# A change to a kernel

A Trainium2 kernel in raw Bass. Each change is traced through the code before it is run; then its result is given, and at the end why.

## The inputs

From the reference program:

~~~python
kernel_name = 'mk_adaln_d1_jaxref_r4_b4c9d0'
~~~

The reference program's inputs, by name, type and shape:

~~~text
L0_attn_x: float32 [1, 4096, 256]
L0_attn_Wq: float32 [256, 256]
L0_attn_bq: float32 [256]
L0_attn_Wk: float32 [256, 256]
L0_attn_bk: float32 [256]
L0_attn_Wv: float32 [256, 256]
L0_attn_bv: float32 [256]
L0_attn_Wo: float32 [256, 256]
L0_attn_bo: float32 [256]
L0_ffn_gate_w: float32 [256, 8]
L0_ffn_gate_b: float32 [8]
L0_ffn_W1: float32 [8, 256, 1024]
L0_ffn_b1: float32 [8, 1024]
L0_ffn_W2: float32 [8, 1024, 256]
L0_ffn_b2: float32 [8, 256]
L0_c: float32 [1, 256]
L0_wmod: float32 [256, 1536]
~~~

## The kernel

This version passes the check below. Parts that the changes do not touch are left out, as marked.

~~~python
from contextlib import ExitStack
import concourse.bass as bass
from concourse import mybir
ALU = mybir.AluOpType
ACT = mybir.ActivationFunctionType
AX = mybir.AxisListType
F32 = mybir.dt.float32
F32R = mybir.dt.float32r
BF16 = mybir.dt.bfloat16
U32 = mybir.dt.uint32
I32 = mybir.dt.int32
P = 128
S = 4096
D = 256
KD = D // P
H = 16
HD = D // H
GH = 4
G = H // GH
NT = S // P
C = 512
NC = S // C
CB = C // P
TERMS = 6
ROWS = TERMS * HD
STACK = ROWS + 3
PARTS = 3 * HD
E = 8
FF = 1024 // P
TILES = (2 * S + E * (P - 1)) // P
# ... lines 31 to 39 left out
LOADS = 4
K_TERM = [0, 0, 0, 1, 1, 2]
Q_TERM = [0, 1, 2, 0, 1, 0]
# ... lines 43 to 51 left out
def load_stack(eng, to, parts, order, heads, tokens, done, rows=STACK):
    for row, of, n in stack_runs(order, rows):
        eng.dma_start(to[row:row + n], parts[of:of + n, heads, tokens]).then_inc(done, 16)
class Tally:
    def __init__(self, sem, base=0):
        self.sem, self.base, self.n = sem, base, 0
# ... lines 58 to 62 left out
def attention_inputs(nc, dram, keep):
    with ExitStack() as ctx:
        def sb(name, shape, dt):
            return ctx.enter_context(nc.sbuf_tensor(name, shape, dt))
        def psum(name, shape, dt):
            return ctx.enter_context(nc.psum_tensor(name, shape, dt))
        def sem(name):
            return ctx.enter_context(nc.semaphore(name))
        ident, gates, v, mod_cols = keep["ident"], keep["gates"], keep["v"], keep["mod_cols"]
# ... lines 72 to 116 left out
        x_in = [sem(f"x_in_{n}") for n in range(LOADS)]
# ... lines 118 to 130 left out
        turned = sem("turned")
# ... lines 132 to 198 left out
        def _(act):
# ... lines 200 to 213 left out
            nc.scalar.copy(mod_raw[:], ps_turn[:, 0, 0:8]).then_inc(act_step, 1)
            nc.scalar.copy(gate_raw[:], ps_k[:, 0, :].rearrange("p (a d) -> p a d", a=2)).then_inc(act_step, 1)
            act.wait_ge(var_ready, 1)
            nc.scalar.activation(std[:], var[:], ACT.Sqrt, bias=eps[:, 0:1]).then_inc(std_ready, 1)
# ... lines 218 to 220 left out
            def normalise(c):
                u = c % 2
                if c >= 2:
                    act.wait_ge(turned, c - 1)
                for j in range(CB):
                    t = c * CB + j
                    nc.scalar.activation(xn[:, u, j, :], x[:, t, :], ACT.Identity, scale=rstd[:, t:t + 1],
                                         bias=shift[:, t:t + 1]).then_inc(xn_ready, 1)
            def modulate(c):
                u = c % 2
                if c >= 2:
                    act.wait_ge(v_ready, c - 1)
                act.wait_ge(turned, c + 1)
                for k in range(KD):
                    nc.scalar.activation(hT_high[:, u, k, :], ps_turn[:, k, :], ACT.Identity,
                                         scale=mod_cols[:, 2 + k:3 + k],
                                         bias=mod_cols[:, k:k + 1]).then_inc(high_ready, 1)
                for k in range(KD):
                    nc.scalar.activation(hT[:, u, k, :], ps_turn[:, k, :], ACT.Identity,
                                         scale=mod_cols[:, 2 + k:3 + k],
                                         bias=mod_cols[:, k:k + 1]).then_inc(h_ready, 1)
            def keep_one(c, n, full, ps, scale, bias):
# ... lines 243 to 245 left out
                for m in range(KD):
                    nc.scalar.activation(full[:, m, :], ps[:, m, :], ACT.Identity, scale=scale,
                                         bias=bias[:, m:m + 1]).then_inc(kq_kept, 1)
# ... lines 249 to 259 left out
        def _(pe):
# ... lines 261 to 276 left out
            def turn(c):
# ... lines 278 to 285 left out
                last.then_inc(turned, 1)
            def project(c, n_out, w_high, w_low, ps):
# ... lines 288 to 291 left out
                for m in range(KD):
                    cols = slice(m * P, (m + 1) * P)
# ... lines 294 to 318 left out
        def _(dve):
# ... lines 320 to 326 left out
            nc.vector.tensor_tensor(silu[:, 3, :], silu[:, 2, :], ccol[:], ALU.mult).then_inc(silu_ready, 1)
            dve.wait_ge(silu_ready, 1)
            dve.wait_ge(pool_step, 2)
            for k in range(KD):
                nc.vector.tensor_scalar(silu_rows[:, k, :], ones[:], silu[:, 3, k:k + 1], None,
                                        ALU.mult).then_inc(rows_ready, 1)
            for n in range(LOADS):
                dve.wait_ge(x_in[n], 16)
                with dve.Fori(n * NT // LOADS, (n + 1) * NT // LOADS) as t:
                    nc.vector.bn_stats(stats[:, bass.ds(t, 1), :].rearrange("p a s -> p (a s)"),
                                       x[:, bass.ds(t, 1), :].rearrange("p a d -> p (a d)")).then_inc(stats_ready, 1)
# ... lines 338 to 345 left out
            nc.vector.scalar_tensor_tensor(out=var[:], in0=dev2[:], scalar=0.25, in1=m2d[:], op0=ALU.mult,
                                           op1=ALU.add).then_inc(var_ready, 1)
# ... lines 348 to 350 left out
            nc.vector.scalar_tensor_tensor(out=shift[:], in0=mean2[:], scalar=-0.5, in1=rstd[:], op0=ALU.mult,
                                           op1=ALU.mult).then_inc(norm_ready, 1)
# ... lines 353 to 364 left out
            nc.vector.scalar_tensor_tensor(out=gates[:], in0=gate_sign[:], scalar=-1.0, in1=gate_size[:],
                                           op0=ALU.add, op1=ALU.mult).then_inc(cols_ready, 1)
            dve.wait_ge(w_in, 16 * 6)
            def split(c, n, full, parts, kept):
                u = c % 2
                dve.wait_ge(kq_kept, (2 * c + n + 1) * KD)
                if c >= 2:
                    dve.wait_ge(kept[u], 16 * (c // 2))
# ... lines 373 to 378 left out
                nc.vector.tensor_tensor(parts[:, u, 2], full[:], parts[:, u, 1],
                                        ALU.subtract).then_inc(parts_ready, 1)
            def split_low(c):
# ... lines 382 to 385 left out
                nc.vector.tensor_tensor(hT_low[:, 0], hT[:, u], hT_high[:, u], ALU.subtract).then_inc(low_ready, 1)
            rows = bv_rows[:].rearrange("p (h d) -> p h d", h=H)
            split_low(0)
            for c in range(NC):
# ... lines 390 to 394 left out
                nc.vector.tensor_tensor(v[:, c * CB:(c + 1) * CB, :, 0:HD],
                                        ps_v[:].rearrange("p j (h d) -> p j h d", h=H),
                                        rows.unsqueeze(1).to_broadcast([P, CB, H, HD]),
                                        ALU.add).then_inc(v_kept, 1)
# ... lines 399 to 404 left out
def score_shifts(nc, dram, keep):
    with ExitStack() as ctx:
        def sb(name, shape, dt):
            return ctx.enter_context(nc.sbuf_tensor(name, shape, dt))
        def psum(name, shape, dt):
            return ctx.enter_context(nc.psum_tensor(name, shape, dt))
        def sem(name):
            return ctx.enter_context(nc.semaphore(name))
        ident = keep["ident"]
# ... lines 414 to 418 left out
        SETS = H * NT // P
# ... lines 420 to 435 left out
        rest = sb("sh_rest", [P, SETS, P], F32)
# ... lines 437 to 453 left out
        turned = sem("sh_turned")
# ... lines 455 to 457 left out
        def load(eng, n, name):
            for part in range(TOKEN_PARTS):
                for m in range(KD):
                    of = dram[name][0:HD, m * HH:(m + 1) * HH, part * W:(part + 1) * W]
                    eng.dma_start(high[n][:, m, part * W:(part + 1) * W], of.rearrange("d h s -> h d s")
                                  ).then_inc(high_in[n][part], 16)
# ... lines 464 to 496 left out
        def _(pe):
# ... lines 498 to 518 left out
            nc.tensor.transpose(ps_small[0:H, 0:P], longest[:], ident[:]).then_inc(small_ready, 1)
# ... lines 520 to 526 left out
            ins.then_inc(turned, 1)
            pe.wait_ge(shift_ready, 2)
            nc.tensor.transpose(ps_small[0:1, 2 * P:3 * P], widest[:], ident[:]).then_inc(small_ready, 1)
        @block.vector
        def _(dve):
            dve.wait_ge(high_in[0][0], 16 * KD)
            dve.wait_ge(pool_step, 4)
            for m in range(KD):
                nc.vector.tensor_tensor(first_keys[:, m],
                                        high[0][:, m, 0:FIRST_KEYS].unsqueeze(1).to_broadcast([P, HH, FIRST_KEYS]),
                                        own[:].unsqueeze(2).to_broadcast([P, HH, FIRST_KEYS]),
                                        ALU.mult).then_inc(keys_ready, 1)
# ... lines 539 to 551 left out
            nc.vector.scalar_tensor_tensor(out=bound2[:], in0=ps_norm[1][:], scalar=SLACK * SLACK,
                                           in1=longest[:].unsqueeze(2).to_broadcast([P, H, NT]),
                                           op0=ALU.mult, op1=ALU.mult).then_inc(bound2_ready, 1)
# ... lines 555 to 559 left out
            nc.vector.tensor_scalar(shift[:], width[:], -1.0, None, ALU.mult).then_inc(shift_ready, 1)
# ... lines 561 to 565 left out
            dve.wait_ge(turned, 1)
# ... lines 567 to 570 left out
            nc.vector.tensor_copy(parts[:, 1], rest[:]).then_inc(parts_ready, 1)
            dve.wait_ge(parts_ready, 2)
            nc.vector.tensor_tensor(parts[:, 2], rest[:], parts[:, 1], ALU.subtract).then_inc(parts_ready, 1)
# ... lines 574 to 581 left out
def row_maxima(nc, dram, keep):
    with ExitStack() as ctx:
        def sb(name, shape, dt):
            return ctx.enter_context(nc.sbuf_tensor(name, shape, dt))
        def psum(name, shape, dt):
            return ctx.enter_context(nc.psum_tensor(name, shape, dt))
        def sem(name):
            return ctx.enter_context(nc.semaphore(name))
        ident, ident_bf, mask = keep["ident"], keep["ident_bf"], keep["mask_qk"]
# ... lines 591 to 593 left out
        Q_IN = 16 * len(stack_runs(Q_TERM, ROWS))
        CUT = 5
        k_rows = sb("mx_k_rows", [ROWS, GH, S], BF16)
        q_rows = sb("mx_q_rows", [ROWS, GH, C], BF16)
# ... lines 598 to 605 left out
        q_in = sem("mx_q_in")
        scored = sem("mx_scored")
        reduced = sem("mx_reduced")
        joined = sem("mx_joined")
        turned = sem("mx_turned")
# ... lines 611 to 621 left out
        def _(sp):
            sp.sem_inc(stored, 16)
            needed = sp.value_load(keep["too_wide"][0:1, 0:1], min_val=0, max_val=1)
            with sp.If(needed > 0):
                with sp.Fori(0, G) as g:
                    with sp.Fori(0, NC) as tile:
                        r = g * NC + tile
                        sp.wait_ge(turned, r + 1)
# ... lines 630 to 635 left out
                            to = dram["q_parts"][PARTS + part, bass.ds(g * GH, GH), bass.ds(tile * C, C)]
# ... lines 637 to 640 left out
        def _(pe):
            pe.sem_inc(turned, 1)
            needed = pe.value_load(keep["too_wide"][0:1, 0:1], min_val=0, max_val=1)
            with pe.If(needed > 0):
                with pe.Fori(0, G) as g:
                    def tile_scores(tile, last):
                        base = pe.snap(g * GROUP_UNITS + units_before(tile))
                        r = g * NC + tile
                        pe.wait_ge(q_in, r * Q_IN + Q_IN)
                        pe.wait_ge(k_in, r * K_IN + K_IN)
                        unit = 0
                        for h in range(GH):
                            for j in range(CB):
# ... lines 654 to 663 left out
                                ins.then_inc(scored, 1)
                                unit += 1
                        if not last:
                            for h in range(GH):
# ... lines 668 to 671 left out
                                nc.tensor.matmul(out, ident_bf[:], mask[:], start=False, stop=True).then_inc(scored, 1)
                                unit += 1
                        if not isinstance(tile, int) or tile > 0:
                            with pe.Fori(0, tile) as kc:
                                for u in range(U):
                                    pe.wait_ge(reduced, base + kc * U + (unit + u + 1))
                                    h, j = u // CB, u % CB
                                    nc.tensor.matmul(ps[:, (unit + u) % BANKS, :], q_rows[:, h, j * P:(j + 1) * P],
                                                     k_rows[:, h, bass.ds(kc * C, C)], start=True,
                                                     stop=True).then_inc(scored, 1)
                        pe.wait_ge(joined, g * GROUP_JOINS + joins_before(tile) + tile * 2 + (0 if last else 2))
                        pe.wait_ge(cut, r * CUT + 1)
                        nc.tensor.transpose(ps_turn[:, 0:P], best[:], ident[:]).then_inc(turned, 1)
                    over_tiles(pe, tile_scores)
        @block.vector
        def _(dve):
# ... lines 688 to 690 left out
            with dve.If(needed > 0):
                with dve.Fori(0, G) as g:
                    def tile_maxima(tile, last):
# ... lines 694 to 696 left out
                        dve.wait_ge(turned, r + 1)
                        unit = 0
                        for h in range(GH):
                            for j in range(CB):
                                dve.wait_ge(scored, base + (unit + 1))
# ... lines 702 to 705 left out
                        if not last:
                            for h in range(GH):
                                dve.wait_ge(scored, base + (unit + 1))
# ... lines 709 to 714 left out
                        if not isinstance(tile, int) or tile > 0:
                            with dve.Fori(0, tile) as kc:
                                dve.wait_ge(joined, joins + kc * 2 + (0 if last else 2))
                                for u in range(U):
                                    dve.wait_ge(scored, base + kc * U + (unit + u + 1))
# ... lines 720 to 723 left out
                        dve.wait_ge(turned, r + 2)
# ... lines 725 to 737 left out
def attention(nc, dram, keep):
    with ExitStack() as ctx:
        def sb(name, shape, dt):
            return ctx.enter_context(nc.sbuf_tensor(name, shape, dt))
        def psum(name, shape, dt):
            return ctx.enter_context(nc.psum_tensor(name, shape, dt))
        def sem(name):
            return ctx.enter_context(nc.semaphore(name))
        ident, v, mixed = (keep[n] for n in ("ident", "v", "mixed"))
        CT = 32
        BANKS = 3
        WIDE = BANKS * C
        RING = 6
        LAG = 3
        TILE_COUNT = G * NC
# ... lines 753 to 759 stand in the diff
        warm = sb("at_warm", [P, 1], F32)
        zeros = sb("at_zeros", [P, CT], F32)
        ps_s = psum("at_scores", [P, 2, WIDE], F32)
# ... lines 763 to 769 stand in the diff
        q_there = sem("at_q_there")
        pv_done = sem("at_pv_done")
        masked = sem("at_masked")
        out_read = sem("at_out_read")
        turned = sem("at_turned")
        inverted = sem("at_inverted")
        normed = sem("at_normed")
        def tile_steps(tile):
            steps = []
            edges = [j for j in (2, 4, 3) if tile * CB + j < NT]
            column = 0
            for j in edges:
                width = C - (j - 1) * P
                steps.append([tile * CB + j, C - width, 0 if j == 2 else 1, 0 if j == 2 else column, width])
                column += 0 if j == 2 else GH * width
            for n, kb in enumerate([tile * CB + 1] + [b for b in range(tile * CB + 1)]):
                steps.append([kb, 0, 2, n * GH * C, C])
            return steps
# ... lines 788 to 793 left out
        def chunk_base(g, tile):
            return g * group_chunks + sum(chunks_of[:tile])
# ... lines 796 to 807 left out
        def edge_runs(tile, n):
            runs = []
            for i, step in enumerate(tiles[tile]):
# ... lines 811 to 817 left out
                    + sum(masks_of[tile][:n + 1]))
        block = ctx.enter_context(nc.Block())
        @block.sync
        def _(sp):
            def load_keys(g):
                half = g % 2
                load_stack(sp, k_rows[:, half * GH * S:(half + 1) * GH * S].rearrange("r (h s) -> r h s", h=GH),
# ... lines 825 to 846 stand in the diff
                    while done < width:
                        at = column + done
                        part = min(width - done, C - at % C)
                        q = q_at + h * C + first + done
                        k = k_at + h * S + kb * P
                        for b in range(0, P, CT):
                            ins = nc.tensor.matmul(ps_s[b:b + CT, c % 2, at:at + part], k_rows[:, k + b:k + b + CT],
                                                   q_rows[:, q:q + part], start=True, stop=True)
                        done += part
                ins.then_inc(scored, 1)
            def product(g, tile, i):
# ... lines 858 to 862 left out
                if kb > tile * CB:
                    pe.wait_ge(masked, masks_upto(g, tile, place(step, GH - 1)[0]))
# ... lines 865 to 871 left out
            def transposes(r):
# ... lines 873 to 877 left out
                ins.then_inc(turned, 1)
# ... lines 879 to 883 left out
            def products(upto):
                while pv[0] < G:
                    g, tile, i = pv
                    if chunk_base(g, tile) + place(tiles[tile][i], GH - 1)[0] >= upto:
# ... lines 888 to 890 left out
                    if pv[2] == len(tiles[tile]):
                        pv[1:] = [tile + 1, 0]
                        if tile + 1 == NC:
                            pv[0:2] = [g + 1, 0]
            turn = 0
            for c, (g, tile, n) in enumerate(order):
# ... lines 897 to 903 stand in the diff
                    turn += 1
                products(c - LAG + 1)
            for upto in range(len(order) - LAG + 1, len(order) + 1):
                pe.wait_ge(exped, upto + 1)
                products(upto)
            transposes(turn)
        @block.gpsimd
        def _(pool):
            for c, (g, tile, n) in enumerate(order):
                for k, (column, spacing, count) in enumerate(edge_runs(tile, n)):
# ... lines 914 to 925 left out
        def _(act):
            nc.scalar.activation(warm[:], ident[:, 0:1], ACT.Exp).then_inc(exped, 1)
            for c, (g, tile, n) in enumerate(order):
                act.wait_ge(scored, c + 1)
# ... lines 930 to 937 left out
        def _(dve):
# ... lines 939 to 941 left out
            for r in range(TILE_COUNT):
                g, tile = r // NC, r % NC
                dve.wait_ge(pv_done, step_base(g, tile) + len(tiles[tile]))
                if r > 0:
                    dve.wait_ge(turned, r)
                nc.vector.tensor_copy(out_T[:], ps_o[:]).then_inc(out_read, 1)
                dve.wait_ge(turned, r + 1)
# ... lines 949 to 952 left out
                nc.vector.tensor_tensor(to.rearrange("p j (h d) -> p j h d", h=GH), heads[:, :, :, 0:HD],
                                        inv[:].unsqueeze(3).to_broadcast([P, CB, GH, HD]),
                                        ALU.mult).then_inc(normed, 1)
def route(nc, dram, keep):
    with ExitStack() as ctx:
        def sb(name, shape, dt):
            return ctx.enter_context(nc.sbuf_tensor(name, shape, dt))
        def psum(name, shape, dt):
            return ctx.enter_context(nc.psum_tensor(name, shape, dt))
        def sem(name):
            return ctx.enter_context(nc.semaphore(name))
        ident, gates, mod_cols, mixed = (keep[n] for n in ("ident", "gates", "mod_cols", "mixed"))
# ... lines 965 to 988 left out
        both = sb("rt_both", [P, CB, E], BF16)
# ... lines 990 to 1011 left out
        owner = sb("rt_owner", [P, TILES + 1], F32)
# ... lines 1013 to 1019 left out
        x_in = [sem(f"rt_x_in_{u}") for u in range(2)]
# ... lines 1021 to 1035 left out
        x_turned = sem("rt_x_turned")
        h_kept = sem("rt_h_kept")
        scored = sem("rt_scored")
# ... lines 1039 to 1048 left out
        ends_ready = sem("rt_ends_ready")
        ends_cleared = sem("rt_ends_cleared")
        bias_ready = sem("rt_bias_ready")
        x_v = dram["x"].rearrange("a (t p) d -> p (a t) d", p=P)
        block = ctx.enter_context(nc.Block())
        def pairs(eng, body, begin, end):
            with eng.Fori(begin, end) as it:
# ... lines 1056 to 1062 stand in the diff
        def _(sp):
            def store_sum(c):
                chunk = bass.ds(c * CB, CB)
                sp.dma_start(sum_v[:, chunk, :], mixed[:, chunk, :]).then_inc(x_stored, 16)
            def load(c, u, it):
                chunk = bass.ds(c * CB, CB)
                sp.wait_ge(m_turned, c + 1)
                sp.dma_start(m_now[:, u], mixed[:, chunk, :]).then_inc(m_in[u], 16)
                sp.wait_ge(sum_ready, c + 1)
# ... lines 1072 to 1081 stand in the diff
                             dram["W2"][e].rearrange("e (f p) d -> p (e f) d", p=P)
                             ).then_inc(keep["weights_in"], 16)
            def load_more(c, u, it):
                load(c, u, it)
                load_w2(c)
            for u in range(2):
                load_more(u, u, 0)
            pairs(sp, load_more, 1, PAIRS // 2)
            pairs(sp, load, PAIRS // 2, PAIRS)
            sp.dma_start(keep["b2"][:], dram["b2"].rearrange("(a e) d -> a e d", a=1).partition_broadcast(P)
                         ).then_inc(keep["weights_in"], 16)
# ... lines 1093 to 1095 left out
            sp.dma_start(dram["sums"][S:S + P, :], zeros[:, 0:D]).then_inc(x_stored, 16)
            sp.wait_ge(ends_ready, 1)
            for e in range(E):
                end = sp.value_load(end_int[0:1, e:e + 1], min_val=e * QROWS, max_val=e * QROWS + S)
                sp.dma_start(dram["queue"][bass.ds(end, P), :], zeros[:]).then_inc(ends_cleared, 16)
# ... lines 1101 to 1106 left out
        def _(pool):
# ... lines 1108 to 1127 left out
            nc.gpsimd.tensor_tensor(bo_gated[:], bo_gated[:], gates[:, 0, :], ALU.mult).then_inc(pool_step, 1)
            pool.wait_ge(pool_step, 11)
            def add_bias(c, u, it):
                pool.wait_ge(x_in[u], it * 16 + 16)
                nc.gpsimd.tensor_tensor(x_now[:, u], x_now[:, u],
                                        bo_gated[:].unsqueeze(1).to_broadcast([P, CB, D]),
                                        ALU.add).then_inc(x_biased, 1)
# ... lines 1135 to 1153 left out
        def _(pe):
            pe.wait_ge(w_in, 16 * 5)
            nc.tensor.transpose(ps_t[:, 0, 0:E * FF], b1_rows[:], ident[0:E * FF, 0:E * FF]).then_inc(b1_turned, 1)
# ... lines 1157 to 1159 left out
            pe.sem_inc(scored, 1)
            pe.wait_ge(pool_step, 11)
            def project(c, u, it):
                pe.wait_ge(m_in[u], it * 16 + 16)
# ... lines 1164 to 1176 left out
            def score_chunk(c, u):
# ... lines 1178 to 1183 left out
                ins.then_inc(x_turned, 1)
# ... lines 1185 to 1190 left out
                ins.then_inc(scored, 1)
# ... lines 1192 to 1215 left out
        def _(act):
# ... lines 1217 to 1222 left out
            act.dma_start(b1_rows[:], dram["b1"].rearrange("e (f p) -> (e f) p", p=P)).then_inc(w_in, 16)
            act.wait_ge(b1_turned, 1)
            nc.scalar.copy(keep["b1"][:], ps_t[:, 0, 0:E * FF]).then_inc(bias_ready, 1)
# ... lines 1226 to 1232 left out
            def keep_turned(c):
                act.wait_ge(m_turned, c + 3)
                act.wait_ge(projected, c + 1)
                nc.scalar.copy(aT[:], ps_a[:]).then_inc(a_kept, 1)
            def normalise(c, u, it):
                act.wait_ge(var_ready, c + 1)
                nc.scalar.activation(std[:], mean_var[:, :, 1], ACT.Sqrt, bias=eps[:, 0:1]).then_inc(std_ready, 1)
                act.wait_ge(norm_ready, c + 1)
                if not isinstance(it, int) or it > 0:
                    act.wait_ge(scattered[u], it * SCATTERS)
                for j in range(CB):
                    nc.scalar.activation(xs[:, u, j, 0:D], mixed[:, bass.ds(c * CB + j, 1), :].rearrange("p a d -> p (a d)"),
                                         ACT.Identity, scale=rstd[:, j:j + 1],
                                         bias=shift[:, j:j + 1]).then_inc(xs_ready, 1)
                act.wait_ge(x_turned, c + 1)
                act.wait_ge(scored, c + 1)
                for k in range(KD):
                    ins = nc.scalar.activation(hT[:, k, :], ps_t[:, k, :], ACT.Identity,
                                               scale=mod_cols[:, 6 + k:7 + k], bias=mod_cols[:, 4 + k:5 + k])
# ... lines 1252 to 1263 left out
        def _(dve):
# ... lines 1265 to 1272 left out
            def sum_chunk(c, u):
                step = Tally(dve_step, c * STEPS + first)
                dve.wait_ge(projected, c + 2)
                nc.vector.tensor_tensor(gated[:], ps_o[:], gates[:, 0, :].unsqueeze(1).to_broadcast([P, CB, D]),
                                        ALU.mult).then_inc(o_read, 1)
# ... lines 1278 to 1280 left out
                nc.vector.tensor_tensor(chunk, gated[:], x_now[:, u], ALU.add).then_inc(sum_ready, 1)
# ... lines 1282 to 1296 left out
                nc.vector.scalar_tensor_tensor(out=shift[:], in0=mean_var[:, :, 0], scalar=-1.0, in1=rstd[:],
                                               op0=ALU.mult, op1=ALU.mult).then_inc(norm_ready, 1)
                assert step.n == STEPS
            def route_chunk(c, u):
# ... lines 1301 to 1305 left out
                dve.wait_ge(scored, c + 2)
                nc.vector.tensor_tensor(score[:], ps_g[:, 0:CB * E].rearrange("p (j e) -> p j e", e=E),
                                        gate_b[:].unsqueeze(1).to_broadcast([P, CB, E]),
                                        ALU.add).then_inc(score_kept, 1)
# ... lines 1310 to 1385 left out
            step.inc(nc.vector.tensor_scalar(keep["owner"][:], owner[0:1, :], -1.0, None, ALU.add))
            step.inc(nc.vector.tensor_scalar(keep["owner_of"][:], owner[:], -1.0 - E, None, ALU.add))
            step.inc(nc.vector.tensor_tensor(begun[0:1], begun[0:1],
                                             offset_step[:].unsqueeze(1).to_broadcast([1, TILES + 1, E]), ALU.mult))
            step.wait(dve)
            step.inc(nc.vector.tensor_reduce(row[:], begun[0:1], AX.X, ALU.add))
            step.wait(dve)
            step.inc(nc.vector.scalar_tensor_tensor(out=row[:], in0=tile_no[0:1, :], scalar=float(P), in1=row[:],
                                                    op0=ALU.mult, op1=ALU.subtract))
            step.wait(dve)
            step.inc(nc.vector.tensor_scalar(keep["row_of_tile"][:], row[:], queue_end[0:1, E - 1:E], None, ALU.min))
            step.wait(dve)
def experts(nc, dram, keep):
    with ExitStack() as ctx:
        def sb(name, shape, dt):
            return ctx.enter_context(nc.sbuf_tensor(name, shape, dt))
        def psum(name, shape, dt):
# ... lines 1403 to 1410 stand in the diff
        sign = sb("ex_sign", [P, 1], F32)
        padding = sb("ex_padding", [P, 1], F32)
        lead = sb("ex_lead", [P, TILES], F32)
        grown = sb("ex_grown", [P, TILES], F32)
        den = sb("ex_den", [P, 1], F32)
# ... lines 1416 to 1421 stand in the diff
        ps_x = psum("ex_ps_x", [P, C], F32)
        ps_h = [psum(f"ex_ps_h_{i}", [P, C], F32) for i in range(HALVES)]
        ps_hT = psum("ex_ps_hT", [P, FF, P], F32)
# ... lines 1425 to 1430 stand in the diff
        h_copied = [sem(f"ex_h_copied_{i}") for i in range(HALVES)]
        h_turned = sem("ex_h_turned")
        rectified = sem("ex_rectified")
        out_done = sem("ex_out_done")
        y_ready = sem("ex_y_ready")
        y_added = sem("ex_y_added")
        meta_step = sem("ex_meta_step")
        meta_read = sem("ex_meta_read")
        grown_ready = sem("ex_grown_ready")
# ... lines 1440 to 1473 stand in the diff
                pool.indirect_dma_start(dram["sums"],
                                        bass.IndirectOffsetOnAxis(ap=answer_to[:, tile:tile + 1], axis=0),
                                        y[:, tile % 2, :], None, compute_op=ALU.add).then_inc(y_added, 16)
            pool.wait_ge(y_added, 16 * TILES)
        @block.tensor
        def _(pe):
            def turn_rows(tile, u, loads):
                pe.wait_ge(x_in[u], loads * 16)
                pe.wait_ge(xT_ready, tile + 1)
# ... lines 1483 to 1499 stand in the diff
                pe.wait_ge(rectified, tile * FF + FF)
                for f in range(FF):
                    ins = nc.tensor.transpose(ps_hT[:, f, :], h[:, f * P:(f + 1) * P], ident[:])
                ins.then_inc(h_turned, 1)
            def second_layer(tile, u):
                e = pe.value_load(owner[0:1, bass.ds(tile, 1)], min_val=0, max_val=E - 1)
                pe.wait_ge(rectified, tile * FF + 2 * FF)
                pe.wait_ge(y_ready, tile + 1)
                for f in range(FF):
                    ins = nc.tensor.matmul(ps_y[u][:, 0:D], hT[:, f, :],
# ... lines 1510 to 1532 stand in the diff
                nc.scalar.activation(grown[:, bass.ds(tile, 1)], lead[:, bass.ds(tile, 1)],
# ... lines 1534 to 1545 stand in the diff
            dve.sem_inc(xT_ready, 1)
            dve.sem_inc(y_ready, 2)
            def modulate(tile):
                dve.wait_ge(x_turned, tile + 3)
# ... lines 1550 to 1556 stand in the diff
                row = x_tile[:, u, :]
                step.inc(nc.vector.tensor_scalar(sign[:], row[:, FIRST:FIRST + 1], owner_of[:, bass.ds(tile, 1)], 2.0,
                                                 ALU.is_equal, ALU.mult))
                step.inc(nc.vector.tensor_scalar(padding[:], row[:, TOKEN:TOKEN + 1], 0.0, spill[:, 0:1],
                                                 ALU.is_equal, ALU.mult))
                step.wait(dve)
                step.inc(nc.vector.scalar_tensor_tensor(out=lead[:, bass.ds(tile, 1)], in0=sign[:], scalar=-1.0,
                                                        in1=row[:, APART:APART + 1], op0=ALU.add, op1=ALU.mult))
                nc.vector.scalar_tensor_tensor(out=answer_to[:, bass.ds(tile, 1)], in0=padding[:], scalar=-1.0,
                                               in1=row[:, TOKEN:TOKEN + 1], op0=ALU.add,
                                               op1=ALU.add).then_inc(meta_read, 1)
                dve.wait_ge(meta_read, tile + 1)
                assert step.n == META
            def copy_hidden(tile):
                dve.wait_ge(hidden[1], tile + 1)
                nc.vector.tensor_copy(h[:, C:2 * C], ps_h[1][:]).then_inc(h_copied[1], 1)
            SHARE = 3
            def answer(tile, u):
                e = dve.value_load(owner[0:1, bass.ds(tile, 1)], min_val=0, max_val=E - 1)
                step = Tally(share_step, tile * SHARE)
                dve.wait_ge(grown_ready, tile + 1)
                step.inc(nc.vector.tensor_scalar_add(den[:], grown[:, bass.ds(tile, 1)], 1.0))
# ... lines 1579 to 1585 stand in the diff
                step.wait(dve)
                nc.vector.scalar_tensor_tensor(out=y[:, u, :], in0=y[:, u, :], scalar=share[:, 0:1],
# ... lines 1588 to 1610 stand in the diff
        dram[name] = nc.dram_tensor(name, (PARTS + STACK - ROWS, H, S), BF16).ap()
    dram["queue"] = nc.dram_tensor("queue", (E * QROWS, WIDTH), F32).ap()
    dram["sums"] = nc.dram_tensor("sums", (S + P, D), F32).ap()
    with ExitStack() as outer:
        def kept(ctx, name, shape, dt):
            keep[name] = ctx.enter_context(nc.sbuf_tensor("kept_" + name, shape, dt))
        keep = {"weights_in": outer.enter_context(nc.semaphore("weights_in"))}
        kept(outer, "ident", [P, P], F32)
        kept(outer, "gates", [P, 2, D], F32)
        kept(outer, "mod_cols", [P, 8], F32)
        kept(outer, "mixed", [P, NT, D], F32)
        with ExitStack() as inner:
            kept(inner, "ident_bf", [P, P], BF16)
            kept(inner, "mask_qk", [P, P], BF16)
            keep["k_in"] = inner.enter_context(nc.semaphore("k_in"))
            kept(inner, "too_wide", [1, 1], I32)
            kept(inner, "v", [P, NT, H, HD + 1], F32)
            attention_inputs(nc, dram, keep)
            kept(inner, "k_rows", [STACK, 2 * GH * S], BF16)
# ... lines 1630 to 1636 stand in the diff
        kept(outer, "owner_of", [P, TILES + 1], F32)
        kept(outer, "spill", [P, 1], F32)
        kept(outer, "owner", [1, TILES + 1], I32)
        kept(outer, "row_of_tile", [1, TILES + 1], I32)
        route(nc, dram, keep)
        experts(nc, dram, keep)
INPUTS = {
    "x": "L0_attn_x", "Wq": "L0_attn_Wq", "bq": "L0_attn_bq", "Wk": "L0_attn_Wk", "bk": "L0_attn_bk",
    "Wv": "L0_attn_Wv", "bv": "L0_attn_bv", "Wo": "L0_attn_Wo", "bo": "L0_attn_bo",
    "gate_w": "L0_ffn_gate_w", "gate_b": "L0_ffn_gate_b", "W1": "L0_ffn_W1", "b1": "L0_ffn_b1",
    "W2": "L0_ffn_W2", "b2": "L0_ffn_b2", "c": "L0_c", "wmod": "L0_wmod",
# ... lines 1648 to 1653 left out
    arrays, dram = {}, {}
# ... lines 1655 to 1657 left out
        dram[name] = nc.dram_tensor(f"in_{name}", a.shape, mybir.dt.from_np(a.dtype), kind="ExternalInput").ap()
# ... lines 1659 to 1661 left out
~~~

## The check

Each version is built for the chip and then run in the instruction-level simulator with its race detector on. The run must end, and the outputs must be finite and agree with the reference within bounds. A version can fail by a data race, a semaphore race, a deadlock, NaN or inf, wrong values, a read of memory that it has not written, or a refusal by the build. The simulator fills memory that was never written with NaN and refuses most reads of bytes that still belong to an earlier tile. The race detector takes semaphore waits and drains, with what follows from them, as order. Queue order serves between TensorE's matmuls and transposes, except in the row-tile case below; on another engine it does not order a compute instruction's write after an earlier compute instruction's read, whatever the distance. It also counts as data races, when nothing orders them, two engines on one PSUM bank and 32-partition quadrant, reads included; two matmuls from different row tiles of one tiling mode into one bank and quadrant; and two Pool instructions in which different Q7 cores both read or both write the same 16 partitions, the cores being counted from each operand's start partition. A wait on an engine's compute instruction covers its earlier compute instructions. Most reads of SBUF or PSUM bytes last written under another tensor's name are refused, padding included.

## Change 1, to the kernel above

~~~diff
--- before.py
+++ after.py
@@ -753,7 +753,8 @@
         K_IN = 16 * len(stack_runs(K_TERM))
         Q_IN = 16 * len(stack_runs(Q_TERM))
         k_rows = keep["k_rows"]
-        q_rows = sb("at_q_rows", [STACK, 2 * GH * C], BF16)
+        Q_BUFFERS = 3
+        q_rows = sb("at_q_rows", [STACK, Q_BUFFERS * GH * C], BF16)
         probs = sb("at_probs", [P, RING, WIDE], F32)
         out_T = sb("at_out_T", [P, C], F32)
         inv = sb("at_inv", [P, CB, GH], F32)
@@ -763,7 +764,7 @@
         ps_o = psum("at_out", [P, C], F32)
         ps_t = psum("at_turn", [P, CB, P], F32)
         k_in = keep["k_in"]
-        q_in = sem("at_q_in")
+        q_in = [sem(f"at_q_in_{u}") for u in range(Q_BUFFERS)]
         ready = sem("at_ready")
         scored = sem("at_scored")
         exped = sem("at_exped")
@@ -825,22 +826,25 @@
                            dram["k_parts"], K_TERM, slice(g * GH, (g + 1) * GH), slice(0, S), k_in)
             for r in range(TILE_COUNT):
                 g, tile = r // NC, r % NC
-                half = r % 2
-                if r >= 2:
-                    sp.wait_ge(turned, r - 1)
-                load_stack(sp, q_rows[:, half * GH * C:(half + 1) * GH * C].rearrange("r (h s) -> r h s", h=GH),
-                           dram["q_parts"], Q_TERM, slice(g * GH, (g + 1) * GH), slice(tile * C, (tile + 1) * C), q_in)
-                sp.wait_ge(q_in, (r + 1) * Q_IN)
+                u = r % Q_BUFFERS
+                if r >= Q_BUFFERS:
+                    done = r - Q_BUFFERS + 1
+                    sp.wait_ge(scored, chunk_base(done // NC, done % NC))
+                load_stack(sp, q_rows[:, u * GH * C:(u + 1) * GH * C].rearrange("r (h s) -> r h s", h=GH),
+                           dram["q_parts"], Q_TERM, slice(g * GH, (g + 1) * GH), slice(tile * C, (tile + 1) * C),
+                           q_in[u])
                 if tile == 3 and g + 1 < G:
                     sp.wait_ge(k_in, (g + 1) * K_IN)
                     load_keys(g + 1)
             sp.wait_ge(k_in, G * K_IN)
+            for u in range(Q_BUFFERS):
+                sp.wait_ge(q_in[u], Q_IN * len(range(u, TILE_COUNT, Q_BUFFERS)))
         @block.tensor
         def _(pe):
             def scores(g, tile, n, c):
                 if c >= 2:
                     pe.wait_ge(exped, c - 1 + 1)
-                k_at, q_at = (g % 2) * GH * S, ((g * NC + tile) % 2) * GH * C
+                k_at, q_at = (g % 2) * GH * S, ((g * NC + tile) % Q_BUFFERS) * GH * C
                 for i, h, column in pieces(tile, n):
                     kb, first, _, _, width = tiles[tile][i]
                     done = 0
@@ -897,7 +901,8 @@
                 if n == 0:
                     if tile == 0:
                         pe.wait_ge(k_in, (g + 1) * K_IN)
-                    pe.wait_ge(q_in, (g * NC + tile + 1) * Q_IN)
+                    r = g * NC + tile
+                    pe.wait_ge(q_in[r % Q_BUFFERS], (r // Q_BUFFERS + 1) * Q_IN)
                 scores(g, tile, n, c)
                 if n == LAG + 1 and c > LAG + 1:
                     transposes(turn)
@@ -1056,7 +1061,6 @@
                 for u in range(2):
                     body(it * 2 + u, u, it)
         PAIRS = NC // 2
-        W1_SHARE = E // NC
         SCATTERS = CB * 2 * 16
         sum_v = dram["sums"][0:S].rearrange("(t p) d -> p t d", p=P)
         @block.sync
@@ -1072,10 +1076,6 @@
                 sp.dma_start(x_now[:, u], x_v[:, chunk, :]).then_inc(x_in[u], 16)
                 if not isinstance(it, int) or it > 0:
                     store_sum(c - 2)
-                share = bass.ds(c * W1_SHARE, W1_SHARE)
-                sp.dma_start(keep["w1"][:, share].rearrange("p e k f -> p (e k) f"),
-                             dram["W1"][share].rearrange("e (k p) f -> p (e k) f", p=P)
-                             ).then_inc(keep["weights_in"], 16)
             def load_w2(e):
                 e = bass.ds(e, 1)
                 sp.dma_start(keep["w2"][:, e].rearrange("p e f d -> p (e f) d"),
@@ -1403,8 +1403,8 @@
             return ctx.enter_context(nc.psum_tensor(name, shape, dt))
         def sem(name):
             return ctx.enter_context(nc.semaphore(name))
-        ident, mod_cols, w1, w2, b1, b2, owner = (
-            keep[n] for n in ("ident", "mod_cols", "w1", "w2", "b1", "b2", "owner"))
+        ident, mod_cols, w2, b1, b2, owner = (
+            keep[n] for n in ("ident", "mod_cols", "w2", "b1", "b2", "owner"))
         HALVES = FF * P // C
         gates, owner_of, spill = keep["gates"], keep["owner_of"], keep["spill"]
         x_tile = sb("ex_x_tile", [P, 2, WIDTH], F32)
@@ -1416,6 +1416,11 @@
         share = sb("ex_share", [P, 1], F32)
         answer_to = sb("ex_answer_to", [P, TILES], U32)
         xT = sb("ex_xT", [P, KD, P], F32)
+        xT_high = sb("ex_xT_high", [P, KD, P], F32R)
+        xT_low = sb("ex_xT_low", [P, KD, P], F32R)
+        w1 = sb("ex_w1", [P, 2, KD, FF * P], F32)
+        w1_high = sb("ex_w1_high", [P, 2, KD, FF * P], F32R)
+        w1_low = sb("ex_w1_low", [P, 2, KD, FF * P], F32R)
         h = sb("ex_h", [P, FF * P], F32)
         hT = sb("ex_hT", [P, FF, P], F32)
         y = sb("ex_y", [P, 2, D], F32)
@@ -1425,6 +1430,11 @@
         ps_y = [psum(f"ex_ps_y_{u}", [P, C], F32) for u in range(2)]
         x_in = [sem(f"ex_x_in_{u}") for u in range(2)]
         w2_in = sem("ex_w2_in")
+        w1_in = [sem(f"ex_w1_in_{u}") for u in range(2)]
+        w1_rounded = sem("ex_w1_rounded")
+        w1_rest = [sem(f"ex_w1_rest_{k}") for k in range(KD)]
+        xT_full = sem("ex_xT_full")
+        xT_rounded = sem("ex_xT_rounded")
         x_turned = sem("ex_x_turned")
         xT_ready = sem("ex_xT_ready")
         hidden = [sem(f"ex_hidden_{i}") for i in range(HALVES)]
@@ -1440,34 +1450,48 @@
         share_step = sem("ex_share_step")
         out_stored = sem("ex_out_stored")
         block = ctx.enter_context(nc.Block())
-        def over_queue(eng, body, done=0):
-            with eng.Fori(done, (TILES - 1) // 2) as it:
-                for u in range(2):
-                    body(it * 2 + (u + 1), (u + 1) % 2, it)
         @block.sync
         def _(sp):
             sp.sem_inc(x_turned, 2)
             def load(tile, u):
                 sp.wait_ge(x_turned, tile + 1)
-                if not isinstance(tile, int) or tile >= 2:
+                if tile >= 2:
                     sp.wait_ge(meta_read, tile - 1)
                 row = sp.value_load(keep["row_of_tile"][0:1, bass.ds(tile, 1)], min_val=0, max_val=E * QROWS - P)
                 sp.dma_start(x_tile[:, u, :], dram["queue"][bass.ds(row, P), :]).then_inc(x_in[u], 16)
+            def load_w1(tile, u):
+                if tile >= 2:
+                    for k in range(KD):
+                        sp.wait_ge(w1_rest[k], tile - 1)
+                e = sp.value_load(owner[0:1, bass.ds(tile, 1)], min_val=0, max_val=E - 1)
+                sp.dma_start(w1[:, u], dram["W1"][bass.ds(e, 1)].rearrange("e (k p) f -> p (e k) f", p=P)
+                             ).then_inc(w1_in[u], 16)
+            load_w1(0, 0)
             load(0, 0)
             load(1, 1)
+            load_w1(1, 1)
             for e in range(E - 3, E):
                 sp.dma_start(w2[:, e], dram["W2"][e].rearrange("(f p) d -> p f d", p=P)).then_inc(w2_in, 16)
-            load(2, 0)
-            over_queue(sp, lambda tile, u, it: load(tile, u), done=1)
-            load(TILES, TILES % 2)
-            sp.wait_ge(x_in[TILES % 2], 16 * ((TILES + 1) // 2))
+            for tile in range(2, TILES):
+                load(tile, tile % 2)
+                load_w1(tile, tile % 2)
             sp.wait_ge(y_added, 16 * TILES)
             sp.dma_start(dram["out"].rearrange("a (p t) d -> p (a t d)", p=P),
                          dram["sums"][0:S].rearrange("(p t) d -> p (t d)", p=P)).then_inc(out_stored, 16)
             sp.wait_ge(out_stored, 16)
         @block.gpsimd
         def _(pool):
+            def rest(tile):
+                pool.wait_ge(w1_rounded, tile + 1)
+                if tile >= 2:
+                    pool.wait_ge(hidden[HALVES - 1], tile - 1)
+                nc.gpsimd.tensor_tensor(w1_low[:, tile % 2, 1], w1[:, tile % 2, 1], w1_high[:, tile % 2, 1],
+                                        ALU.subtract).then_inc(w1_rest[1], 1)
+            rest(0)
+            rest(1)
             for tile in range(TILES):
+                if tile + 2 < TILES:
+                    rest(tile + 2)
                 pool.wait_ge(y_ready, tile + 3)
                 if tile > 0:
                     pool.wait_ge(y_added, 16 * tile)
@@ -1483,17 +1507,19 @@
                 for k in range(KD):
                     ins = nc.tensor.transpose(ps_x[:, k * P:(k + 1) * P], x_tile[:, u, k * P:(k + 1) * P], ident[:])
                 ins.then_inc(x_turned, 1)
-            def first_layer(tile):
-                e = pe.value_load(owner[0:1, bass.ds(tile, 1)], min_val=0, max_val=E - 1)
+            def first_layer(tile, u):
                 pe.wait_ge(xT_ready, tile + 2)
+                pe.wait_ge(xT_rounded, tile + 1)
+                for k in range(KD):
+                    pe.wait_ge(w1_rest[k], tile + 1)
                 for i in range(HALVES):
                     pe.wait_ge(h_copied[i], tile + 1)
-                    for k in range(KD):
-                        ins = nc.tensor.matmul(ps_h[i][:], xT[:, k, :],
-                                               w1[:, bass.ds(e, 1), k, i * C:(i + 1) * C].rearrange(
-                                                   "p a f -> p (a f)"), start=k == 0, stop=k == KD - 1)
+                    cols = slice(i * C, (i + 1) * C)
+                    for n, (x_part, w) in enumerate(((xT_high, w1_high), (xT_high, w1_low), (xT_low, w1_high))):
+                        for k in range(KD):
+                            ins = nc.tensor.matmul(ps_h[i][:], x_part[:, k, :], w[:, u, k, cols],
+                                                   start=n == 0 and k == 0, stop=n == 2 and k == KD - 1)
                     ins.then_inc(hidden[i], 1)
-                return e
             def turn_hidden(tile):
                 for i in range(HALVES):
                     pe.wait_ge(h_copied[i], tile + 2)
@@ -1510,23 +1536,41 @@
                                            w2[:, bass.ds(e, 1), f, :].rearrange("p a d -> p (a d)"),
                                            start=f == 0, stop=f == FF - 1)
                 ins.then_inc(out_done, 1)
-            pe.wait_ge(keep["weights_in"], 16 * (1 + NC + E - 3))
+            pe.wait_ge(keep["weights_in"], 16 * (1 + E - 3))
             turn_rows(0, 0, 1)
-            first_layer(0)
+            first_layer(0, 0)
             pe.wait_ge(w2_in, 16 * 3)
             turn_rows(1, 1, 1)
             turn_hidden(0)
             def tile_steps(tile, u, it):
-                first_layer(tile)
-                turn_rows(tile + 1, 1 - u, it + 2)
+                first_layer(tile, u)
+                if tile + 1 < TILES:
+                    turn_rows(tile + 1, 1 - u, it + 2)
                 second_layer(tile - 1, 1 - u)
                 turn_hidden(tile)
-            over_queue(pe, tile_steps)
+            for tile in range(1, TILES):
+                tile_steps(tile, tile % 2, (tile - 1) // 2)
             second_layer(TILES - 1, (TILES - 1) % 2)
         @block.scalar
         def _(act):
             act.sem_inc(h_copied[0], 1)
             act.sem_inc(rectified, FF)
+            def round_w1(tile):
+                u = tile % 2
+                act.wait_ge(w1_in[u], (tile // 2 + 1) * 16)
+                if tile >= 2:
+                    act.wait_ge(hidden[HALVES - 1], tile - 1)
+                    for k in range(KD):
+                        act.wait_ge(w1_rest[k], tile - 1)
+                nc.scalar.copy(w1_high[:, u], w1[:, u]).then_inc(w1_rounded, 1)
+            def round_x(tile):
+                act.wait_ge(x_turned, tile + 3)
+                if tile >= 1:
+                    act.wait_ge(hidden[HALVES - 1], tile)
+                for k in range(KD):
+                    ins = nc.scalar.activation(xT_high[:, k, :], ps_x[:, k * P:(k + 1) * P], ACT.Identity,
+                                               scale=mod_cols[:, 6 + k:7 + k], bias=mod_cols[:, 4 + k:5 + k])
+                ins.then_inc(xT_rounded, 1)
             def tile_steps(tile):
                 e = act.value_load(owner[0:1, bass.ds(tile, 1)], min_val=0, max_val=E - 1)
                 act.wait_ge(meta_read, tile + 1)
@@ -1534,12 +1578,19 @@
                                      ACT.Exp).then_inc(grown_ready, 1)
                 act.wait_ge(hidden[0], tile + 1)
                 nc.scalar.copy(h[:, 0:C], ps_h[0][:]).then_inc(h_copied[0], 1)
+                if tile + 1 < TILES:
+                    round_x(tile + 1)
+                if tile + 2 < TILES:
+                    round_w1(tile + 2)
                 act.wait_ge(h_turned, tile + 1)
                 for f in range(FF):
                     nc.scalar.activation(hT[:, f, :], ps_hT[:, f, :], ACT.Relu,
                                          bias=b1[:, bass.ds(e * FF + f, 1)]).then_inc(rectified, 1)
-            tile_steps(0)
-            over_queue(act, lambda tile, u, it: tile_steps(tile))
+            round_w1(0)
+            round_x(0)
+            round_w1(1)
+            for tile in range(TILES):
+                tile_steps(tile)
         @block.vector
         def _(dve):
             dve.sem_inc(h_copied[1], 1)
@@ -1550,7 +1601,16 @@
                 for k in range(KD):
                     ins = nc.vector.tensor_scalar(xT[:, k, :], ps_x[:, k * P:(k + 1) * P], mod_cols[:, 6 + k:7 + k],
                                                   mod_cols[:, 4 + k:5 + k], ALU.mult, ALU.add)
-                ins.then_inc(xT_ready, 1)
+                ins.then_inc(xT_full, 1)
+                dve.wait_ge(xT_full, tile + 1)
+                dve.wait_ge(xT_rounded, tile + 1)
+                nc.vector.tensor_tensor(xT_low[:], xT[:], xT_high[:], ALU.subtract).then_inc(xT_ready, 1)
+            def rest(tile):
+                dve.wait_ge(w1_rounded, tile + 1)
+                if tile >= 2:
+                    dve.wait_ge(hidden[HALVES - 1], tile - 1)
+                nc.vector.tensor_tensor(w1_low[:, tile % 2, 0], w1[:, tile % 2, 0], w1_high[:, tile % 2, 0],
+                                        ALU.subtract).then_inc(w1_rest[0], 1)
             META = 3
             def read_meta(tile, u):
                 step = Tally(meta_step, tile * META)
@@ -1579,7 +1639,7 @@
                 step.wait(dve)
                 step.inc(nc.vector.reciprocal(share[:], den[:]))
                 dve.wait_ge(out_done, tile + 1)
-                if not isinstance(tile, int) or tile >= 2:
+                if tile >= 2:
                     dve.wait_ge(y_added, tile * 16 - 16)
                 step.inc(nc.vector.tensor_tensor(y[:, u, :], ps_y[u][:, 0:D],
                                                  b2[:, bass.ds(e, 1), :].rearrange("p a d -> p (a d)"), ALU.add))
@@ -1588,23 +1648,22 @@
                                                in1=gates[:, 1, :], op0=ALU.mult, op1=ALU.mult).then_inc(y_ready, 1)
                 assert step.n == SHARE
             modulate(0)
+            rest(0)
             read_meta(0, 0)
             copy_hidden(0)
             modulate(1)
             read_meta(1, 1)
-            def tile_steps(tile, u, it):
+            rest(1)
+            def tile_steps(tile, u):
                 copy_hidden(tile)
-                modulate(tile + 1)
-                if not isinstance(tile, int) or tile + 1 < TILES:
+                if tile + 1 < TILES:
+                    modulate(tile + 1)
                     read_meta(tile + 1, 1 - u)
+                if tile + 2 < TILES:
+                    rest(tile + 2)
                 answer(tile - 1, 1 - u)
-            for tile in (1, 2):
-                tile_steps(tile, tile % 2, 0)
-            with dve.Fori(1, (TILES - 1) // 2 - 1) as it:
-                for u in range(2):
-                    tile_steps(it * 2 + (u + 1), (u + 1) % 2, it)
-            for tile in (TILES - 2, TILES - 1):
-                tile_steps(tile, tile % 2, 0)
+            for tile in range(1, TILES):
+                tile_steps(tile, tile % 2)
             answer(TILES - 1, (TILES - 1) % 2)
 def adaln_attention_experts(nc, dram):
     for name in ("k_parts", "q_parts"):
@@ -1630,7 +1689,6 @@
             score_shifts(nc, dram, keep)
             row_maxima(nc, dram, keep)
             attention(nc, dram, keep)
-        kept(outer, "w1", [P, E, KD, FF * P], F32)
         kept(outer, "w2", [P, E, FF, D], F32)
         kept(outer, "b1", [P, E * FF], F32)
         kept(outer, "b2", [P, E, D], F32)
~~~

### Trace

1. The diff in order.
 - Attention: `q_rows` goes from two slots to `Q_BUFFERS = 3`, and `q_in` becomes three semaphores.
 - Attention SP: slot reuse now waits on `scored` instead of `turned`, and the per-load `q_in` wait moves to the end. PE indexes `r % 3`.
 - Route: the W1 loads on `weights_in` go.
 - Experts buffers: `w1`, `w1_high`, `w1_low` (two slots each), `xT_high` and `xT_low` are new; `w1_high`, `w1_low`, `xT_high`, `xT_low` are F32R.
 - Experts semaphores: `w1_in`, `w1_rounded`, `w1_rest`, `xT_full` and `xT_rounded` are new.
 - Experts SP: loops unrolled, `load_w1` added, the extra `load(TILES)` dropped.
 - Pool and DVE: each gets a `rest`. PE: three products per half. ACT: `round_w1` and `round_x`. DVE: `modulate` also forms `xT_low`.
 - Outer: the kept `w1` goes.

2. Attention slots. Is slot u overwritten while PE still reads it? For r=3, `done` is 1 and the wait is `scored >= chunk_base(0, 1)`, the chunk count of tile 0, the last user of slot 0. For r=11, `done` is 9 and the base is (1, 1), so every chunk through r=8 is counted. For r=31, `done` is 29, covering r=28. `ins.then_inc(scored, 1)` sits on each chunk's last matmul, and matmuls complete in program order (the Trainium skill, TensorE). Closed.

3. `q_in[r % 3]` must reach `(r // 3 + 1) * Q_IN`. Slot 0 is refilled at r=3 only after tile 0's scores, and those waited for the full first count. Two loads of one slot are therefore never in flight together.
 `load_keys(g + 1)` runs at r = 8g+3 after `scored >= chunk_base` of r-2, which covers all of group g-1, the earlier user of that key half. Closed.

4. Space. `q_rows` grows by 4 KiB per partition. In experts, 64 KiB of kept `w1` is exchanged for 3 × 16 KiB plus 2 KiB, which is smaller. In attention the printed names (k_rows 65536, v 34816, mixed 32768, probs 36864, q_rows 12288, gates and out_T 2048 each, and small ones) make about 187,000 bytes, far below 208 KiB. Left-out tensors are not counted, but the margin is wide.

5. `weights_in`. Eight W1 increments leave route (one per chunk, NC=8), and the PE target drops from `1 + NC + E - 3` to `1 + E - 3`. The difference is exactly eight. Closed.

6. W1 slots, TILES = 9208 // 128 = 71. `load_w1(2, 0)` waits `w1_rest[k] >= 1` on both k, so both rests of tile 0 have read `w1[:, 0]`. Each rest waited for `w1_rounded`, so ACT's read is over too.
 `round_w1(2)` waits `hidden[1] >= 1` and both rests at 1 before writing `w1_high[:, 0]`. `rest(2)` waits `hidden[1] >= 1` before writing `w1_low[:, 0]`. PE's first layer waits for both rests at tile+1. At tile 70, `load_w1` needs rest 69 increments, which come from tiles 0 to 68. Closed.

7. Does the chain stall? DVE's `tile_steps(1)` runs `rest(3)` before `answer(0)`; that needs `w1_rounded >= 4` from ACT's `tile_steps(1)`. ACT needs `hidden[0] >= 2`, then `x_turned >= 5` and `hidden[1] >= 2`. PE supplies these from `first_layer(1)` and `turn_rows(2)`, neither of which awaits `answer(0)`. `load_w1(3)` needs two rests only. Pool's `rest(2)` precedes scatter 0 and needs `w1_rounded >= 3`, which ACT gives in `tile_steps(0)`. No cycle appears. At the end `turn_rows`, `modulate` and `read_meta` all stop at tile 70 together.

8. Operands. Pool's `rest` works on SBUF only. `xT_high` and `xT_low` are F32R with F32R weights, and both sides of each matmul match. Every new name is written in experts before PE's waits pass. Whether value loads unrolled 71 times exhaust registers is not shown.

9. `xT_high` and `xT_low` reuse. `round_x(t)` overwrites `xT_high` after `x_turned >= t+3`; `turn_rows(t)` waited `xT_ready >= t+1`, hence DVE's subtract of t-1 is over. It also waits `hidden[1] >= t`, so PE has finished the old values. DVE's subtract waits `xT_rounded`, inheriting that. Closed for SBUF.

10. `ps_x` has a new reader. It is `psum("ex_ps_x", [P, C], F32)`: 512 fp32, one 2 KiB bank on all four quadrants. DVE's `modulate` does `dve.wait_ge(x_turned, tile + 3)` and directly `tensor_scalar(xT[:, k, :], ps_x[...])`. ACT's `round_x` does `act.wait_ge(x_turned, tile + 3)` and then `activation(xT_high[:, k, :], ps_x[...])`. Is there any order between these two reads?
 Tile 0: x_turned starts at 2, and `turn_rows(0)` makes it 3. DVE's first work is `modulate(0)`, released at 3. ACT runs `round_w1(0)` and then `round_x(0)`, released by the same 3. `round_w1(0)` waits only for `w1_in[0]`, which has no link to DVE.
 The later waits, `dve.wait_ge(xT_full, ...)` and `dve.wait_ge(xT_rounded, ...)`, come after DVE's PSUM reads and order only the subtract. ACT never waits on `xT_full`.

11. Does a later tile order them? Tile 1: DVE has passed `hidden[1] >= 1` in `copy_hidden(0)`, ACT passes the same count in `round_x(1)`, and both then await `x_turned >= 4`. Neither waits for the other's read. Tile 70 has the same form. PE's rewrite of the bank is ordered, since `xT_ready` follows both reads, but the two reads are not.
 The Trainium skill's PSUM page says that ScalarE and VectorE on one bank and quadrant at once collide, reads against reads included. The check counts that as a data race.

12. Ranking. The attention changes, semaphore counts, space and weight slots close. The unordered ACT and DVE reads of `ps_x` exist from tile 0 on every schedule, before any wrong value could reach an output. The forecast is a PSUM bank conflict between `round_x` and `modulate`, reported as a data race.

Verdict before the run: it fails with a data race (chance of passing: 4 in 100).

### Result

The version failed with a data race.

~~~text
PsumBankConflict: PSUM bank conflict (core 0): Activation READ(ex_ps_x) and the earlier DVE READ(ex_ps_x) both use PSUM bank 0, partitions 0-31, and nothing orders them: the earlier instruction is DVE instruction #586 and engine Activation is only synchronized with DVE instructions through #584.
Prior Instruction I-36151 : DVE TensorScalarPtr out=[dt.float32@ex_xT_set+128:[[256, 128], [1, 128]]] in=[dt.float32@ex_ps_x_set+128:[[512, 128], [1, 128]], dt.float32@kept_mod_cols_set+7:[[8, 128], [1, 1]], dt.float32@kept_mod_cols_set+5:[[8, 128], [1, 1]]] op0=AluOpType.mult reverse0=False op1=AluOpType.add reverse1=False apply_transpose=False is_tensor_scalar_addr=False is_scalar_tensor_tensor=False is_tensor_tensor_scan=False negate_second_output=False  update:S[ex_xT_full]++1
Current Instruction I-30545 : ACT Activation wait:S[ex_x_turned]>=3 out=[dt.float32r@ex_xT_high_set:[[256, 128], [1, 128]]] in=[dt.float32@ex_ps_x_set:[[512, 128], [1, 128]], dt.float32@kept_mod_cols_set+4:[[8, 128], [1, 1]], dt.float32@kept_mod_cols_set+6:[[8, 128], [1, 1]], 0] func=ActivationFunctionType.Identity 
~~~

## Trying a fix

Step 10 found it: the message pairs DVE #586, the `xT_full` increment of `modulate(0)`, with ACT's `x_turned>=3` read of `ex_ps_x`, while ACT knows DVE only through #584. `round_x` must wait for `xT_full`; DVE already awaits `xT_rounded` only after its reads.

~~~diff
--- before.py
+++ after.py
@@ -1566,4 +1566,5 @@
             def round_x(tile):
                 act.wait_ge(x_turned, tile + 3)
+                act.wait_ge(xT_full, tile + 1)
                 if tile >= 1:
                     act.wait_ge(hidden[HALVES - 1], tile)
~~~

`xT_full` reaches `tile + 1` on DVE's last read of the bank, so ACT reads after it on all 71 tiles, and PE's rewrite still follows both through `xT_ready`. The new edge could close a cycle, but before `modulate(t + 1)` DVE needs only `hidden[1]`, roundings through `w1_rounded >= t + 2` and `answer(t - 2)`, all supplied without `round_x(t + 1)`. What remains is a hidden fault, such as the accuracy of the three F32R products. Chance of passing: 83 in 100.

The patched version deadlocked.

~~~text
DeadlockException: Deadlock detected!
simulate(): machine quiescent with 7 timeline(s) still parked — deadlock:
  The program has branches, so an instruction said to be still to come may never run.
  Core 0: PE is stuck at I-30379 (EventSemaphore, just before kernel.py:1520): ex_w1_rest_0 (Sem222) is 70 and must be >= 71. Everything found on this core that adds to it has run; DVE I-39011 (TensorTensor, kernel.py:1613) is the last in program order.
  Core 0: ACT is stuck at I-36157 (TensorCopy, kernel.py:1581): ex_hidden_0 (Sem228) is 70 and must be >= 71. PE I-30385 (Matmult, kernel.py:1520) would add 1, but comes 6 instructions after I-30379, where PE is stuck.
  Core 0: DVE is stuck at I-39075 (TensorCopy, kernel.py:1633): ex_hidden_1 (Sem229) is 70 and must be >= 71. PE I-30392 (Matmult, kernel.py:1520) would add 1, but comes 12 instructions after I-30379, where PE is stuck.
[cut]
~~~

### A second try, on top of the first

The first fault is gone: no bank conflict shows, and a fault that it hid appears. PE waits at `kernel.py:1520` for `ex_w1_rest_0` at 71, but it holds 70 and DVE has run every printed increment. DVE calls `rest(0)`, `rest(1)`, then `rest(tile + 2)` from `tile_steps(1)` on, hence tiles 3 to 70: 2 + 68 = 70. The change's `tile_steps` starts at 1, so `rest(2)` is never called. Until tile 70 the count was made up by the next tile's increment, and tile 2 was multiplied with a stale `w1_low[:, 0, 0]`. ACT at `ex_hidden_0` and DVE at `ex_hidden_1` only wait for PE. The message is cut after DVE. The repair must add `rest(2)` on DVE, after `modulate(1)`, which ACT's `round_x(1)` awaits before `round_w1(2)`. Pool's loop starts at 0 and has its `rest(2)`.

~~~diff
--- before.py
+++ after.py
@@ -1656,4 +1656,5 @@
             read_meta(1, 1)
             rest(1)
+            rest(2)
             def tile_steps(tile, u):
                 copy_hidden(tile)
~~~

`w1_rest[0]` now receives 71 increments, one per tile and in tile order. `rest(2)` waits for `w1_rounded >= 3`, which ACT gives in `tile_steps(0)` once `hidden[1] >= 1`, `xT_full >= 2` and both rests of tile 0 are in; DVE has supplied its part by then, so no cycle closes. The earlier run reached tile 70 without a race. What remains is the final comparison, where the F32R products are first judged, and any fault near the end. Chance of passing: 86 in 100.

The patched version passed the check.

The run confirms both mends together: with `act.wait_ge(xT_full, tile + 1)` and `rest(2)` every wait is met and the outputs agree; nothing was run on a chip. Both cure their faults. What is given up is the overlap of ACT's and DVE's reads of `ps_x`; the rest of the change stays. The first try's "DVE needs only" leaves out `xT_rounded >= t + 1` in `modulate(t)`, which `round_x(t)` supplies earlier. Its "must wait for `xT_full`" is too strict: the rule asks only that one engine's reads come after the other's, in either order.

## Why change 1 failed

The first fault is decided by the Trainium skill's PSUM page: ScalarE and VectorE on one bank and quadrant at once collide, reads against reads included. Before the change DVE's `modulate` alone read `ps_x`, and `xT_ready` guarded PE's rewrite of it. On a chip overlapping reads raise `PSUM_COLLISION` and mostly return wrong data; the failing version was not run there.

The second fault is decided by counting. A wait for at least a count does not know which tile raised it, so a skipped call stays unseen while later calls make up the number, and the last wait finds none left. Before the change there was no such chain: `w1` was loaded whole for all experts, and PE awaited it once through `weights_in`.

The trace in hindsight. The forecast was right about the first fault; steps 10 and 11 decided it.

Step 6 is false in "which come from tiles 0 to 68": on DVE the calls skip tile 2. Its sentence on `rest(2)` writing `w1_low[:, 0]` holds for Pool's half alone, and its "Closed" is false. Step 7 looked for a cycle and found none, but a total that falls one short also stalls the kernel, as the first try's run showed. Step 12's "semaphore counts, space and weight slots close" is false of the counts and the weight slots for the same reason. Step 11's "both then await `x_turned >= 4`" reverses ACT's order: `round_x` waits on `x_turned` first and on `hidden[HALVES - 1]` after it, though the two reads are unordered all the same. The patched version adds `rest(2)`, giving 71.

Step 8 left register use open; the runs show that the build got through.

To carry over. When work on a PSUM tile is split between ScalarE and VectorE, check that their accesses to one bank and 32-partition quadrant, reads included, are ordered against each other, not just each against TensorE. When a loop runs ahead by two tiles, list the prologue calls and compare the total increments with the last wait.
